# A change to a kernel

A Trainium2 kernel in raw Bass. Each change is traced through the code before it is run; then its result is given, and at the end why.

## The inputs

The reference program's inputs, by name, type and shape:

~~~text
x: float32 [50000, 128]
src: int32 [25000]
dst: int32 [25000]
edge_attr_128: float32 [25000, 128]
edge_weight: float32 [25000]
L0_gnn_lin_w: float32 [128, 128]
L0_gnn_att_src: float32 [1, 8, 16]
L0_gnn_att_dst: float32 [1, 8, 16]
L0_gnn_gat_bias: float32 [128]
L0_gnn_proj_w: float32 [128, 128]
L0_gnn_proj_b: float32 [128]
L0_gnn_ln_gamma: float32 [128]
L0_gnn_ln_beta: float32 [128]
L1_gnn_globals_g: float32 [1, 128]
L1_gnn_W_e_k: float32 [128, 128]
L1_gnn_W_e_b: float32 [128]
L1_gnn_eps: float32 [1, 1]
L1_gnn_W1: float32 [256, 512]
L1_gnn_b1: float32 [512]
L1_gnn_W2: float32 [512, 128]
L1_gnn_b2: float32 [128]
L2_gnn_factors: float32 [50000, 128]
L2_gnn_Wm: float32 [256, 128]
L2_gnn_bm: float32 [128]
L2_gnn_Wc: float32 [256, 128]
L2_gnn_bc: float32 [128]
L3_gnn_weight: float32 [128, 128]
L3_gnn_bias: float32 [1, 128]
L3_gnn_ln_gamma: float32 [128]
L3_gnn_ln_beta: float32 [128]
~~~

## The kernel

This version passes the check below. Parts that the changes do not touch are left out, as marked.

~~~python
import concourse.bass as bass
from concourse import mybir
from contextlib import ExitStack
F32, I32, BF16 = mybir.dt.float32, mybir.dt.int32, mybir.dt.bfloat16
ALU = mybir.AluOpType
ACT = mybir.ActivationFunctionType
P = 128
D = 128
N, E = 50000, 25000
HEADS, HD = 8, 16
HID = 512
SLOTS = 4
BLK = P * SLOTS
NBLK = 98
# ... lines 15 to 22 stand in the diff
LO = 256
LN_EPS = 1e-5
SKIP = 1.0e6
LOWEST = -3.0e38
class Tally:
    def __init__(self, eng, sem, per):
        self.eng, self.sem, self.per = eng, sem, per
    def begin(self, turn):
        self.base, self.n = turn * self.per, 0
    def inc(self, instruction):
        self.n += 1
        instruction.then_inc(self.sem, 1)
    def wait(self):
        self.eng.wait_ge(self.sem, self.base + self.n)
    def end(self):
        assert self.n == self.per, f"per must be {self.n}"
def tables(nc):
# ... lines 40 to 49 left out
def new_block(nc, ctx, sems):
    def zero():
        with nc.Block() as after:
            @after.gpsimd
            def _(pool):
                pool.dma_reset()
                for s in sems:
# ... lines 57 to 59 left out
def prepare(nc, a, w):
    with ExitStack() as c:
        loaded, folded, vec, step = (c.enter_context(nc.semaphore(n)) for n in
                                     ("w_loaded", "w_folded", "w_vec", "w_step"))
        ps = c.enter_context(nc.psum_tensor("w_ps", [P, 4, 512], F32))
        att = c.enter_context(nc.sbuf_tensor("w_att", [P, 2], F32))
# ... lines 66 to 84 left out
        def _(sp):
            for dst, src in loads:
                sp.dma_start(dst, src).then_inc(loaded, 16)
        @block.vector
        def _(dve):
            nc.vector.memset(w["eps"][:, :], LN_EPS)
            dve.wait_ge(loaded, 16 * len(loads))
            for k in range(2):
                nc.vector.tensor_scalar(attm[:, k * HEADS:(k + 1) * HEADS], w["hmask"][:, :], att[:, k:k + 1], None,
                                        ALU.mult).then_inc(vec, 1)
            nc.vector.tensor_scalar(w["eps1"][:, :], w["eps1"][:, :], 1.0, None, ALU.add).then_inc(step, 1)
# ... lines 96 to 98 left out
            nc.vector.tensor_tensor(w["b1"][:, :], ps[:, 2, 0:4], b1[:, :], ALU.add).then_inc(step, 1)
            dve.wait_ge(step, 2)
        @block.tensor
        def _(pe):
            pe.wait_ge(loaded, 16 * len(loads))
# ... lines 104 to 109 left out
def sort_edges(nc, a, w, t, which):
# ... lines 111 to 113 left out
    with ExitStack() as c:
        def sb(name, shape, dt=F32):
            return c.enter_context(nc.sbuf_tensor(f"s{which}_{name}", shape, dt))
        sems = []
        def sem(name):
            sems.append(c.enter_context(nc.semaphore(f"s{which}_{name}")))
            return sems[-1]
        srcc, dstc, keyi = sb("srcc", [P, TILES], I32), sb("dstc", [P, TILES], I32), sb("keyi", [P, 2, TILES], I32)
        rec = sb("rec", [P, TILES, 4])
# ... lines 123 to 136 left out
        loaded, vec, hots, counted, seeded, base_ok = (sem(n) for n in ("loaded", "vec", "hots", "counted", "seeded", "base"))
# ... lines 138 to 141 left out
        sems += sent
        block = new_block(nc, c, sems)
        @block.sync
        def _(sp):
            for dst, src in ((srcc[:, :], a["src_col"]), (dstc[:, :], a["dst_col"]), (rec[:, :, 2:4], a["rec_col"]),
                             (iota[:, :], a["iota"]), (iotap[:, :], a["iotap"]), (tri[:, :, :], a["tri"])):
                sp.dma_start(dst, src).then_inc(loaded, 16)
            sp.dma_start(out[EPAD:SROWS, :], a["sentinel"]).then_inc(loaded, 16)
            sp.sem_inc(rows_free, 1)
            with sp.Fori(0, STEPS) as i:
                sp.wait_ge(rows_free, i + 1)
                sp.dma_start(krow[:, :], row[:, bass.ds(i * BLK, BLK)].to_broadcast([P, BLK])).then_inc(rows_in, 16)
            sp.wait_ge(loaded, 16 * 7)
        @block.gpsimd
        def _(pool):
            limit = pool.to_reg(SROWS - 1)
            def scatter(g, u):
                pool.wait_ge(p4_ready, g + 1)
                pool.sem_inc(gate, 1)
                for j in range(SLOTS):
                    nc.gpsimd.indirect_dma_start(out, bass.IndirectOffsetOnAxis(ap=pos4[:, u, j:j + 1], axis=0),
                                                 rec4[:, u, j, :], None, bounds_check=limit,
                                                 oob_is_err=False).then_inc(sent[u], 16)
# ... lines 165 to 171 left out
        def _(dve):
            own = dve
            nc.vector.memset(zero[:, :], 0.0).then_inc(vec, 1)
            dve.wait_ge(loaded, 16 * 7)
            keys = dstc if which == "dst" else srcc
# ... lines 177 to 180 left out
            nc.vector.tensor_scalar(keyi[:, 1, :], keys[:, :], LO - 1, None, ALU.bitwise_and).then_inc(vec, 1)
# ... lines 182 to 193 left out
            dve.wait_ge(counted, SLOTS + TILES)
# ... lines 195 to 198 left out
            nc.vector.tensor_tensor(start[:, :, :], incl[:, :, :], cnt_ps[:, :, :], ALU.subtract).then_inc(vec, 1)
# ... lines 200 to 228 left out
            own.wait_ge(picked, TILES + 2)
# ... lines 230 to 233 left out
            def hand(g, u):
                nc.vector.tensor_copy(pos4[:, u, :], posi[:, bass.ds(g * SLOTS, SLOTS)])
                nc.vector.tensor_copy(rec4[:, u, :, :], rec[:, bass.ds(g * SLOTS, SLOTS), :]).then_inc(p4_ready, 1)
# ... lines 237 to 253 left out
        def _(pe):
# ... lines 255 to 274 left out
            nc.tensor.matmul(cnt_ps[:, :, :], w["ident"][:, :], start[:, :, :], start=True, stop=True).then_inc(seeded, 1)
            with pe.Fori(0, STEPS) as i:
                pe.wait_ge(hot_t, i + 1)
                for j in range(SLOTS):
# ... lines 279 to 284 left out
                    pe.wait_ge(hots, TILES + i * SLOTS + j + 1)
                    count_tile(j).then_inc(updated, 1)
AHEAD = 4
def done(eng, sem, g, before=0):
    eng.wait_ge(sem, g + (AHEAD + 1 - before))
def reused(eng, sem, value):
    if not (isinstance(value, int) and value == 0):
        eng.wait_ge(sem, value)
def pipelined(eng, stages, count, unroll):
    longest = max(lag for _, lag in stages)
    head = longest + unroll
    turns = (count - head) // unroll
    def step(tau, i):
        for stage, lag in stages:
            at = tau - lag
            if i is None:
                if 0 <= at < count:
                    stage(at, at // unroll, at % unroll)
            else:
                stage(i * unroll + at, i + at // unroll, at % unroll)
    for tau in range(head):
        step(tau, None)
    with eng.Fori(0, turns) as i:
        for u in range(unroll):
            step(head + u, i)
    for tau in range(head + turns * unroll, count + longest):
        step(tau, None)
class Phase:
# ... lines 313 to 315 left out
    def sb(self, name, shape, dt=F32):
        return self.ctx.enter_context(self.nc.sbuf_tensor(f"{self.name}_{name}", shape, dt))
    def ps(self, name, shape):
        return self.ctx.enter_context(self.nc.psum_tensor(f"{self.name}_{name}", shape, F32))
    def sem(self, name):
        self.all.append(self.ctx.enter_context(self.nc.semaphore(f"{self.name}_{name}")))
        return self.all[-1]
    def dma(self, w, n):
        first = sum(s in w["dma"] for s in self.all)
        self.all += w["dma"][first:first + n]
        return w["dma"][first:first + n]
    def sems(self, name, n):
        return [self.sem(f"{name}{k}") for k in range(n)]
    def step(self, *names):
        made = [self.sem(n) for n in names]
        self.steps += made
        return made
# ... lines 333 to 337 left out
def transposes4(nc, out, src, ident):
    for j in range(SLOTS):
        last = nc.tensor.transpose(out[:, j * P:(j + 1) * P], src[:, j, 0:D], ident[:, :])
    return last
# ... lines 342 to 344 left out
        last = nc.vector.bn_stats(st[:, j, :], src[:, j, 0:D])
# ... lines 346 to 349 left out
        last = nc.vector.bn_aggr(mv[:, j, :], st[:, j, :])
# ... lines 351 to 353 left out
        last = nc.scalar.activation(out[:, j, 0:D], src[:, j, 0:D], func, bias=shift(j), scale=scale(j))
    return last
def attention_inputs(nc, a, w, t):
    with ExitStack() as c:
        ph = Phase(nc, c, "A")
# ... lines 359 to 362 left out
        loaded, stored = ph.sems("loaded", 4), ph.dma(w, 4)
        s_stat, s_sd, s_rs, s_h, s_tr, s_hT, s_mm, s_o = ph.step("stat", "sd", "rs", "h", "tr", "hT", "mm", "o")
        ch1, ch2 = ph.sems("ch", 2)
        block = new_block(nc, c, ph.all)
        @block.sync
        def _(sp):
            ph.start(sp)
            def load(g, q, m):
                done(sp, s_h, g, 4)
                sp.dma_start(x[:, m], blocks4(a["x"], g * BLK)).then_inc(loaded[m], 16)
# ... lines 373 to 384 left out
        def _(dve):
            c1, c2 = Tally(dve, ch1, 1), Tally(dve, ch2, 1)
# ... lines 387 to 403 left out
            def evacuate(g, q, m):
                b = m % 2
                done(dve, s_mm, g)
                reused(dve, stored[m], q * 32)
                nc.vector.tensor_copy(o[:, m], psO[:, b, :, 0:AW]).then_inc(s_o, 1)
# ... lines 409 to 421 left out
            def evacuate(g, q, m):
                b = m % 2
                done(act, s_tr, g)
                done(act, s_mm, g, 2)
                nc.scalar.activation(hT[:, b], psT[:, b], ACT.Copy).then_inc(s_hT, 1)
# ... lines 427 to 442 left out
def attention_outputs(nc, a, w, t):
    with ExitStack() as c:
        ph = Phase(nc, c, "B")
        x, ga, xb = ph.sb("x", [P, 4, SLOTS, D]), ph.sb("ga", [P, 4, SLOTS, D]), ph.sb("xb", [P, 2, SLOTS, D])
# ... lines 447 to 450 left out
        loaded, stored = ph.sems("loaded", 4), ph.dma(w, 4)
        s_xb, s_tr, s_gT, s_mm, s_st1, s_sd1, s_rs1, s_y, s_st2, s_sd2, s_xo = ph.step(
            "xb", "tr", "gT", "mm", "st1", "sd1", "rs1", "y", "st2", "sd2", "xo")
        ch1, ch2, ch3, ch4 = ph.sems("ch", 4)
# ... lines 455 to 458 left out
            def load(g, q, m):
                done(sp, s_xb, g, 4)
                done(sp, s_tr, g, 4)
                sp.dma_start(ga[:, m], blocks4(t["gat"], g * BLK)).then_inc(loaded[m], 16)
                sp.dma_start(x[:, m], blocks4(a["x"], g * BLK)).then_inc(loaded[m], 16)
# ... lines 464 to 523 left out
            def evacuate(g, q, m):
                b = m % 2
                done(act, s_tr, g)
                done(act, s_mm, g, 2)
                nc.scalar.activation(gT[:, b], psT[:, b], ACT.Copy).then_inc(s_gT, 1)
# ... lines 529 to 543 left out
        def _(pe):
            def turn(g, q, m):
# ... lines 546 to 557 left out
def mlp(nc, a, w, t):
    with ExitStack() as c:
        ph = Phase(nc, c, "C")
# ... lines 561 to 564 left out
        loaded, stored = ph.sems("loaded", 4), ph.dma(w, 4)
# ... lines 566 to 568 left out
        ch1, ch2 = ph.sems("ch", 2)
        block = new_block(nc, c, ph.all)
        @block.sync
        def _(sp):
            ph.start(sp)
            def load(g, q, m):
                done(sp, s_xb, g, 4)
                done(sp, s_h, g, 4)
                done(sp, s_hh, g, 4)
                sp.dma_start(x[:, m], blocks4(t["x1"], g * BLK)).then_inc(loaded[m], 16)
                sp.dma_start(ag[:, m], blocks4(t["sum_dst"], g * BLK)).then_inc(loaded[m], 16)
# ... lines 580 to 595 left out
        def _(dve):
            c1, c2 = Tally(dve, ch1, 2), Tally(dve, ch2, 1)
# ... lines 598 to 602 left out
            def evacuate(g, q, m):
                b = m % 2
                done(dve, s_tr, g)
                done(dve, s_up, g, 2)
                nc.vector.tensor_copy(hT[:, b], psT[:, b]).then_inc(s_hT, 1)
# ... lines 608 to 625 left out
            def finish(g, q, m):
# ... lines 627 to 631 left out
                nc.vector.scalar_tensor_tensor(xo[:, m, :, D + 1:XW], mv[:, b, :, 0:1], -1.0, xo[:, m, :, D:D + 1], ALU.mult, ALU.mult).then_inc(s_xo, 1)
# ... lines 633 to 635 left out
        def _(act):
            def node(g, q, m):
                b = m % 2
                act.wait_ge(loaded[m], q * 32 + 32)
# ... lines 640 to 655 left out
        def _(pe):
            def turn(g, q, m):
# ... lines 658 to 660 left out
                transposes4(nc, psT[:, b], hh[:, b], w["ident"]).then_inc(s_tr, 1)
# ... lines 662 to 683 left out
def factor_update(nc, a, w, t):
    with ExitStack() as c:
        ph = Phase(nc, c, "D")
# ... lines 687 to 690 left out
        loaded, stored = ph.sems("loaded", 4), ph.dma(w, 4)
        s_h, s_xh, s_ta, s_th, s_aT, s_hT, s_mm, s_st, s_sd, s_xo = ph.step("h", "xh", "ta", "th", "aT", "hT", "mm", "st", "sd", "xo")
        ch1, ch2 = ph.sems("ch", 2)
        block = new_block(nc, c, ph.all)
        @block.sync
        def _(sp):
            ph.start(sp)
            def load(g, q, m):
                done(sp, s_xh, g, 4)
                done(sp, s_ta, g, 4)
                sp.dma_start(ag[:, m], blocks4(t["sum_src"], g * BLK)).then_inc(loaded[m], 16)
                sp.dma_start(x[:, m], blocks4(t["x2"], g * BLK)).then_inc(loaded[m], 16)
# ... lines 703 to 718 left out
        def _(dve):
            c1, c2 = Tally(dve, ch1, 3), Tally(dve, ch2, 1)
            def evacuate(g, q, m):
                b = m % 2
                done(dve, s_ta, g)
                done(dve, s_mm, g, 2)
                nc.vector.tensor_copy(aT[:, b], psA[:, b]).then_inc(s_aT, 1)
            def add(g, q, m):
# ... lines 727 to 734 left out
                c1.wait()
                c1.inc(nc.vector.scalar_tensor_tensor(xo[:, m, :, 0:D], o[:, b], 0.0, xh[:, m], ALU.max, ALU.add))
                c1.wait()
                stats4(ph, c1, xo[:, m], st[:, b], mv[:, b]).then_inc(s_st, 1)
                c1.end()
            def finish(g, q, m):
# ... lines 741 to 744 left out
                c2.wait()
                nc.vector.scalar_tensor_tensor(xo[:, m, :, D + 1:XW], mv[:, b, :, 0:1], -1.0, xo[:, m, :, D:D + 1], ALU.mult, ALU.mult).then_inc(s_xo, 1)
# ... lines 747 to 749 left out
        def _(act):
            def node(g, q, m):
                b = m % 2
                act.wait_ge(loaded[m], q * 32 + 32)
# ... lines 754 to 756 left out
            def evacuate(g, q, m):
                b = m % 2
                done(act, s_th, g)
                done(act, s_mm, g, 2)
                nc.scalar.activation(hT[:, b], psT[:, b], ACT.Copy).then_inc(s_hT, 1)
# ... lines 762 to 768 left out
        def _(pe):
            def turn_sums(g, q, m):
                b = m % 2
                pe.wait_ge(loaded[m], q * 32 + 32)
                done(pe, s_aT, g, 2)
                transposes4(nc, psA[:, b], ag[:, m], w["ident"]).then_inc(s_ta, 1)
            def turn(g, q, m):
# ... lines 776 to 778 left out
                transposes4(nc, psT[:, b], h[:, b], w["ident"]).then_inc(s_th, 1)
# ... lines 780 to 789 left out
def graph_output(nc, a, w, t, out):
    with ExitStack() as c:
        ph = Phase(nc, c, "E")
# ... lines 793 to 798 left out
        loaded, loaded_x, stored = ph.sems("loaded", 4), ph.sems("loaded_x", 4), ph.dma(w, 4)
        s_xb, s_tr, s_aT, s_mm, s_z, s_zm, s_e, s_st, s_ve, s_rs, s_nm, s_y, s_xo = ph.step(
            "xb", "tr", "aT", "mm", "z", "zm", "e", "st", "ve", "rs", "nm", "y", "xo")
        ch1, ch2 = ph.sems("ch", 2)
# ... lines 803 to 805 left out
        def _(sp):
            ph.start(sp)
            def load(g, q, m):
                done(sp, s_tr, g, 4)
                sp.dma_start(ag[:, m], blocks4(t["sum_src"], g * BLK)).then_inc(loaded[m], 16)
# ... lines 811 to 815 left out
        def _(pool):
            nc.gpsimd.memset(half[:, :], -0.5).then_inc(s_half, 1)
            pool.wait_ge(s_half, 1)
            def clip(g, q, m):
# ... lines 820 to 847 left out
        def _(dve):
            c1, c2 = Tally(dve, ch1, 2), Tally(dve, ch2, 1)
# ... lines 850 to 856 left out
            def elu(g, q, m):
# ... lines 858 to 864 left out
                c1.wait()
                stats4(ph, c1, u[:, b], st[:, b], mv[:, b]).then_inc(s_st, 1)
                c1.end()
            def scale(g, q, m):
                b = m % 2
                done(dve, s_rs, g)
                nc.vector.scalar_tensor_tensor(nm[:, b, :], mv[:, b, :, 0], -1.0, rs[:, b, :], ALU.mult, ALU.mult).then_inc(s_nm, 1)
            def add(g, q, m):
# ... lines 873 to 878 left out
                c2.wait()
# ... lines 880 to 883 left out
        def _(act):
            def evacuate(g, q, m):
                b = m % 2
                done(act, s_tr, g)
                done(act, s_mm, g, 2)
                nc.scalar.activation(aT[:, b], psT[:, b], ACT.Copy).then_inc(s_aT, 1)
            def exponential(g, q, m):
                b = m % 2
                done(act, s_z, g)
                done(act, s_st, g, 2)
                nc.scalar.activation(rz[:, b], z[:, b], ACT.Relu)
                done(act, s_zm, g)
                nc.scalar.activation(e[:, b], zm[:, b], ACT.Exp).then_inc(s_e, 1)
# ... lines 897 to 903 left out
        def _(pe):
            def turn(g, q, m):
                b = m % 2
                pe.wait_ge(loaded[m], q * 16 + 16)
                done(pe, s_aT, g, 2)
                transposes4(nc, psT[:, b], ag[:, m], w["ident"]).then_inc(s_tr, 1)
# ... lines 910 to 917 left out
def clear_sums(nc, t):
    with ExitStack() as c:
        zero = c.enter_context(nc.sbuf_tensor("z_zero", [P, 8 * D], F32))
        ready, cleared = c.enter_context(nc.semaphore("z_ready")), c.enter_context(nc.semaphore("z_cleared"))
# ... lines 922 to 926 left out
        def _(sp):
            sp.wait_ge(ready, 1)
            with sp.Fori(0, NPAD // (8 * P)) as i:
                for table in (t["sum_dst"], t["sum_src"]):
                    sp.dma_start(table[bass.ds(i * 8 * P, 8 * P), :].rearrange("(p j) d -> p (j d)", p=P),
                                 zero[:, :]).then_inc(cleared, 16)
            sp.wait_ge(cleared, 2 * 16 * (NPAD // (8 * P)))
class Edges(Phase):
    def __init__(self, nc, ctx, w, name, table, key, first, second, widths):
# ... lines 936 to 951 stand in the diff
                done(sp, s, g, 4)
            sp.dma_start(self.rec[:, m], self.table[bass.ds(g * BLK, BLK), :].rearrange("(j p) f -> p j f", p=P)).then_inc(self.loaded[m], 16)
            sp.dma_start(self.nxt[:, m], self.table[bass.ds(g * BLK + 1, BLK), self.key:self.key + 1].rearrange("(j p) f -> p (j f)", p=P),
# ... lines 955 to 980 stand in the diff
        self.nc.vector.memset(self.kr[:, 1, BLK:BLK + 1], -1.0)
        self.nc.vector.memset(self.sums[:, 1, BLK - 1:BLK], 0.0).then_inc(self.init, 1)
        dve.wait_ge(self.init, 1)
    def evacuate(self, dve):
        def stage(g, q, m):
            b = m % 2
            done(dve, self.s_back, g)
            reused(dve, self.scattered[(m + 2) % 4], (q + m // 2) * 16 * SLOTS)
            self.nc.vector.tensor_copy(self.rows[:, b], self.psB[:, :].rearrange("p (j d) -> p j d", j=SLOTS)).then_inc(self.s_rows, 1)
        return stage
    def run_pool(self, pool, tables, target, users):
        nc = self.nc
# ... lines 993 to 1022 stand in the diff
            done(pe, self.s_kr, g, 1)
            for j in range(SLOTS):
                last = self.nc.tensor.transpose(self.psK[:, j * P:(j + 1) * P],
                                                self.rec[:, m, j, self.key:self.key + 1].to_broadcast([P, P]), self.ident[:, :])
            last.then_inc(self.s_k, 1)
        return stage
    def back(self, pe):
        def stage(g, q, m):
            done(pe, self.s_scan, g)
            done(pe, self.s_rows, g, 1)
            for j in range(SLOTS):
                last = self.nc.tensor.transpose(self.psB[:, j * P:(j + 1) * P], self.sums[:, m % 2, j * P:(j + 1) * P], self.ident[:, :])
            last.then_inc(self.s_back, 1)
        return stage
    def key_copy(self, act):
        def stage(g, q, m):
            b = m % 2
            done(act, self.s_k, g)
            done(act, self.s_kr, g, 1)
            done(act, self.s_flag, g, 2)
            act.wait_ge(self.init, 1)
            self.nc.scalar.activation(self.kr[:, b, 0:1], self.kr[:, 1 - b, BLK:BLK + 1], ACT.Copy)
            self.nc.scalar.activation(self.kr[:, b, 1:BLK + 1], self.psK[:, :], ACT.Copy).then_inc(self.s_kr, 1)
        return stage
def message_edges(nc, a, w, t, layer):
    with ExitStack() as c:
        if layer == 1:
            ph = Edges(nc, c, w, "F1", t["by_dst"], 1, 0, 2, [XW, D])
            tables, target = [t["x1"], a["edge_attr"]], t["sum_dst"]
        elif layer == 2:
            ph = Edges(nc, c, w, "F2", t["by_src"], 0, 0, 1, [XW, D])
            tables, target = [t["x2"], a["factors"]], t["sum_src"]
        else:
            ph = Edges(nc, c, w, "F3", t["by_src"], 0, 1, None, [XW])
            tables, target = [t["x3"]], t["sum_src"]
        ph.ident = w["ident"]
        nt = len(tables)
        h = ph.sb("h", [P, 2, SLOTS, D])
        bT, hT, msg = ph.sb("bT", [P, 2, BLK]), ph.sb("hT", [P, 2, BLK]), ph.sb("msg", [P, 2, BLK])
        zc, zb, ex, den, num = (ph.sb(n, [P, 2, BLK]) for n in ("zc", "zb", "ex", "den", "num"))
        psE, psH, psZ = ph.ps("psE", [P, BLK]), ph.ps("psH", [P, BLK]), ph.ps("psZ", [P, 2, BLK])
        s_h, s_hw, s_te, s_bT, s_th, s_hT, s_z, s_zb, s_zc, s_ex = ph.step("h", "hw", "te", "bT", "th", "hT", "z", "zb", "zc", "ex")
        ch = ph.sem("ch")
        block = new_block(nc, c, ph.all)
# ... lines 1067 to 1073 stand in the diff
        @block.vector
        def _(dve):
            ph.clear(dve)
            c1 = Tally(dve, ch, 4)
            def operand(g, q, m):
                done(dve, s_te, g)
                done(dve, s_z, g, 2)
                nc.vector.tensor_copy(bT[:, m % 2], psE[:, :]).then_inc(s_bT, 1)
            def weigh(g, q, m):
                done(dve, s_h, g)
                nc.vector.tensor_tensor(h[:, m % 2], h[:, m % 2], ph.rec[:, m, :, 3:4].to_broadcast([P, SLOTS, D]), ALU.mult).then_inc(s_hw, 1)
            def clip(g, q, m):
                done(dve, s_zb, g)
                done(dve, s_ex, g, 2)
                nc.vector.tensor_scalar(zc[:, m % 2], zb[:, m % 2], 30.0, None, ALU.min).then_inc(s_zc, 1)
            def mish(g, q, m):
# ... lines 1090 to 1092 left out
                c1.begin(g)
                c1.inc(nc.vector.scalar_tensor_tensor(num[:, b], ex[:, b], 2.0, ex[:, b], ALU.add, ALU.mult))
                c1.wait()
                c1.inc(nc.vector.tensor_scalar(den[:, b], num[:, b], 2.0, None, ALU.add))
                c1.inc(nc.vector.tensor_tensor(num[:, b], num[:, b], zb[:, b], ALU.mult))
                c1.wait()
                c1.inc(nc.vector.reciprocal(den[:, b], den[:, b]))
                c1.wait()
                nc.vector.tensor_tensor(msg[:, b], num[:, b], den[:, b], ALU.mult).then_inc(ph.s_msg, 1)
                c1.end()
            def scan(g, q, m):
                b = m % 2
                done(dve, ph.s_msg if layer < 3 else s_z, g)
                done(dve, ph.s_flag, g)
                done(dve, ph.s_scan, g, 1)
# ... lines 1108 to 1135 stand in the diff
                done(act, s_z, g, 2)
                nc.scalar.activation(hT[:, m % 2], psH[:, :], ACT.Copy).then_inc(s_hT, 1)
            def message(g, q, m):
                done(act, s_z, g)
                done(act, ph.s_scan, g, 2)
# ... lines 1141 to 1159 stand in the diff
                transposes4(nc, psH[:, :], h[:, m % 2], w["ident"]).then_inc(s_th, 1)
            def product1(g, q, m):
# ... lines 1162 to 1168 stand in the diff
                                            stop=(j == SLOTS - 1))
                last.then_inc(s_z, 1)
            def product2(g, q, m):
                b = m % 2
                done(pe, s_bT, g)
                done(pe, s_hT, g)
                done(pe, ph.s_msg, g, 2)
                nc.tensor.matmul(psZ[:, b], w["wm"][:, 0, :], hT[:, b], start=True, stop=False)
                nc.tensor.matmul(psZ[:, b], w["wm"][:, 1, :], bT[:, b], start=False, stop=True).then_inc(s_z, 1)
            def turn_weighed(g, q, m):
                done(pe, s_hw, g)
                done(pe, ph.s_scan, g, 2)
# ... lines 1181 to 1202 stand in the diff
        ch1, ch2, ch3 = ph.sems("ch", 3)
        block = new_block(nc, c, ph.all)
        def heads(x):
            return x.unsqueeze(3).to_broadcast([P, SLOTS, HEADS, HD])
        def split(x):
            return x.rearrange("p j (h f) -> p j h f", h=HEADS)
# ... lines 1209 to 1249 stand in the diff
                done(dve, s_m, g)
                done(dve, s_r, g, 2)
# ... lines 1252 to 1273 stand in the diff
                b = m % 2
                done(dve, ph.s_back, g)
# ... lines 1276 to 1307 stand in the diff
                done(pe, s_v, g)
                done(pe, s_m, g, 1)
                ph.apart(pe)
                for j in range(SLOTS):
                    last = nc.tensor.transpose(psV[0:HEADS, j * P:(j + 1) * P], v[:, m % 2, j, :], w["ident"][:, :])
                last.then_inc(s_vT, 1)
            def turn_maximum(g, q, m):
                done(pe, s_m, g)
                done(pe, s_lm, g, 1)
                ph.apart(pe)
                for j in range(SLOTS):
                    last = nc.tensor.transpose(psS[:, j, :], m_[:, m % 2, 1 + j * P:1 + (j + 1) * P], w["ident"][0:HEADS, 0:HEADS])
                last.then_inc(s_mT, 1)
            def turn_rows(g, q, m):
                b = m % 2
# ... lines 1323 to 1333 stand in the diff
                done(pe, ph.s_rows, g, 1)
                for j in range(SLOTS):
# ... lines 1336 to 1342 stand in the diff
        def sb(name, shape):
            return c.enter_context(nc.sbuf_tensor("k_" + name, shape, F32))
        w = {n: sb(n, [P, k]) for n, k in (
            ("ident", P), ("hmask", HEADS), ("wl", AW), ("proj", D), ("c0", D), ("g0", D), ("be0", D), ("we", D), ("bee", 1),
            ("eps1", 1), ("eps", 1), ("w1", HID), ("b1", 4), ("b2", D), ("bm", 1), ("bc", D), ("w3", D), ("b3", D),
# ... lines 1348 to 1354 stand in the diff
        sort_edges(nc, a, w, t, "src")
        attention_inputs(nc, a, w, t)
        attention_edges(nc, a, w, t)
        attention_outputs(nc, a, w, t)
        message_edges(nc, a, w, t, 1)
        mlp(nc, a, w, t)
# ... lines 1361 to 1364 left out
def kernel(**inputs):
# ... lines 1366 to 1369 left out
    def rows(x, count, fill=0):
# ... lines 1371 to 1379 left out
    rec = np.zeros((EPAD, 2), np.float32)
# ... lines 1381 to 1407 left out
~~~

## The check

Each version is built for the chip and then run in the instruction-level simulator with its race detector on. The run must end, and the outputs must be finite and agree with the reference within bounds. A version can fail by a data race, a semaphore race, a deadlock, NaN or inf, wrong values, a read of memory that it has not written, or a refusal by the build. The simulator fills memory that was never written with NaN and refuses most reads of bytes that still belong to an earlier tile.

## Change 1, to the kernel above

~~~diff
--- before.py
+++ after.py
@@ -15,8 +15,8 @@
 NPAD = NBLK * BLK
 TILES = 196
 EPAD = TILES * P
-GROUPS = 50
-SROWS = (GROUPS + 2) * BLK + 16
+GROUPS = TILES // SLOTS
+SROWS = EPAD + 16
 PAD_ROWS = SROWS - EPAD
 AW = D + 2 * HEADS
 XW = D + 2
@@ -936,16 +936,16 @@
         super().__init__(nc, ctx, name)
         self.table, self.key, self.fields = table, key, (first, second)
         self.rec, self.nxt = self.sb("rec", [P, 4, SLOTS, 4]), self.sb("nxt", [P, 4, SLOTS])
-        self.index = self.sb("index", [P, 4, 3, SLOTS], I32)
+        self.index, self.goal = self.sb("index", [P, 4, 2, SLOTS], I32), self.sb("goal", [P, 4, SLOTS], I32)
         self.same = self.sb("same", [P, 4, SLOTS])
-        self.got = [self.sb(f"got{k}", [P, 2, SLOTS, n]) for k, n in enumerate(widths)]
+        self.got = [self.sb(f"got{k}", [P, 4, SLOTS, n]) for k, n in enumerate(widths)]
         self.kr, self.flag = self.sb("kr", [P, 2, BLK + 1]), self.sb("flag", [P, 2, BLK])
         self.sums, self.rows = self.sb("sums", [P, 2, BLK]), self.sb("rows", [P, 2, SLOTS, D])
         self.psK, self.psB = self.ps("psK", [P, BLK]), self.ps("psB", [P, BLK])
-        self.loaded, self.gathered, self.scattered = self.sems("loaded", 4), self.dma(w, 2), self.dma(w, 4)
+        self.loaded, self.gathered, self.scattered = self.sems("loaded", 4), self.dma(w, 4), self.dma(w, 4)
         self.own, self.init = self.sem("own"), self.sem("init")
-        self.s_idx, self.s_k, self.s_kr, self.s_flag, self.s_msg, self.s_scan, self.s_back, self.s_rows = self.step(
-            "idx", "k", "kr", "flag", "msg", "scan", "back", "rows")
+        self.s_idx, self.s_goal, self.s_k, self.s_kr, self.s_flag, self.s_msg, self.s_scan, self.s_back, self.s_rows = self.step(
+            "idx", "goal", "k", "kr", "flag", "msg", "scan", "back", "rows")
     def load(self, sp, users):
         def stage(g, q, m):
             for s in users:
@@ -955,26 +955,30 @@
                          allow_slow_non_contiguous=True).then_inc(self.loaded[m], 16)
         return stage
     def indices(self, dve):
+        def stage(g, q, m):
+            dve.wait_ge(self.loaded[m], q * 32 + 32)
+            reused(dve, self.gathered[m], q * 16 * SLOTS * sum(f is not None for f in self.fields))
+            for k, field in enumerate(self.fields):
+                if field is not None:
+                    last = self.nc.vector.tensor_copy(self.index[:, m, k], self.rec[:, m, :, field])
+            last.then_inc(self.s_idx, 1)
+        return stage
+    def goals(self, dve):
         nc, tally = self.nc, Tally(dve, self.own, 1)
         def stage(g, q, m):
-            dve.wait_ge(self.loaded[m], q * 32 + 32)
             reused(dve, self.scattered[m], q * 16 * SLOTS)
-            done(dve, self.s_idx, g, 1)
             tally.begin(g)
-            for k, field in enumerate(self.fields):
-                if field is not None:
-                    nc.vector.tensor_copy(self.index[:, m, k], self.rec[:, m, :, field])
             tally.inc(nc.vector.tensor_tensor(self.same[:, m], self.nxt[:, m], self.rec[:, m, :, self.key], ALU.is_equal))
             tally.wait()
-            nc.vector.scalar_tensor_tensor(self.index[:, m, 2], self.same[:, m], SKIP, self.rec[:, m, :, self.key],
-                                           ALU.mult, ALU.add).then_inc(self.s_idx, 1)
+            nc.vector.scalar_tensor_tensor(self.goal[:, m], self.same[:, m], SKIP, self.rec[:, m, :, self.key],
+                                           ALU.mult, ALU.add).then_inc(self.s_goal, 1)
             tally.end()
         return stage
-    def flags(self, dve):
+    def flags(self, dve, user):
         def stage(g, q, m):
             b = m % 2
             done(dve, self.s_kr, g)
-            done(dve, self.s_scan, g, 2)
+            done(dve, user, g, 2)
             self.nc.vector.tensor_tensor(self.flag[:, b], self.kr[:, b, 1:BLK + 1], self.kr[:, b, 0:BLK], ALU.is_equal).then_inc(self.s_flag, 1)
         return stage
     def clear(self, dve):
@@ -993,30 +997,29 @@
         limits = [pool.to_reg(x.shape[0] - 1) for x in tables]
         last = pool.to_reg(NPAD - 1)
         def gather(g, q, m):
-            b = m % 2
             done(pool, self.s_idx, g)
             for s in users:
-                done(pool, s, g, 2)
+                done(pool, s, g, 4)
             self.apart(pool)
             for k, x in enumerate(tables):
                 for j in range(SLOTS):
-                    nc.gpsimd.indirect_dma_start(self.got[k][:, b, j, :], None, x,
+                    nc.gpsimd.indirect_dma_start(self.got[k][:, m, j, :], None, x,
                                                  bass.IndirectOffsetOnAxis(ap=self.index[:, m, k, j:j + 1], axis=0),
-                                                 bounds_check=limits[k], oob_is_err=True).then_inc(self.gathered[b], 16)
+                                                 bounds_check=limits[k], oob_is_err=True).then_inc(self.gathered[m], 16)
         def scatter(g, q, m):
             done(pool, self.s_rows, g)
+            done(pool, self.s_goal, g)
             self.apart(pool)
             for j in range(SLOTS):
-                nc.gpsimd.indirect_dma_start(target, bass.IndirectOffsetOnAxis(ap=self.index[:, m, 2, j:j + 1], axis=0),
+                nc.gpsimd.indirect_dma_start(target, bass.IndirectOffsetOnAxis(ap=self.goal[:, m, j:j + 1], axis=0),
                                              self.rows[:, m % 2, j, :], None, bounds_check=last, oob_is_err=False
                                              ).then_inc(self.scattered[m], 16)
-        pipelined(pool, [(gather, 0), (scatter, 2)], GROUPS, 4)
-        for b in range(2):
-            pool.wait_ge(self.gathered[b], 16 * SLOTS * len(tables) * (GROUPS // 2))
+        pipelined(pool, [(gather, 0), (scatter, 6)], GROUPS, 4)
         for m in range(4):
+            pool.wait_ge(self.gathered[m], 16 * SLOTS * len(tables) * ((GROUPS + 3 - m) // 4))
             pool.wait_ge(self.scattered[m], 16 * SLOTS * ((GROUPS + 3 - m) // 4))
     def arrived(self, eng, q, m, tables):
-        eng.wait_ge(self.gathered[m % 2], (2 * q + m // 2 + 1) * 16 * SLOTS * tables)
+        eng.wait_ge(self.gathered[m], (q + 1) * 16 * SLOTS * tables)
     def key_rows(self, pe):
         def stage(g, q, m):
             pe.wait_ge(self.loaded[m], q * 32 + 32)
@@ -1067,7 +1070,7 @@
         @block.sync
         def _(sp):
             ph.start(sp)
-            pipelined(sp, [(ph.load(sp, [ph.s_idx, ph.s_k] + ([s_hw] if layer == 3 else [])), 0)], GROUPS, 4)
+            pipelined(sp, [(ph.load(sp, [ph.s_idx, ph.s_goal, ph.s_k] + ([s_hw] if layer == 3 else [])), 0)], GROUPS, 4)
         @block.gpsimd
         def _(pool):
             ph.run_pool(pool, tables, target, [s_h] + ([s_te] if nt == 2 else []))
@@ -1108,28 +1111,31 @@
                 done(dve, ph.s_back, g, 2)
                 nc.vector.tensor_tensor_scan(ph.sums[:, b], ph.flag[:, b], msg[:, b] if layer < 3 else psZ[:, b],
                                              ph.sums[:, 1 - b, BLK - 1:BLK], ALU.mult, ALU.add).then_inc(ph.s_scan, 1)
-            index, flags, evacuate = ph.indices(dve), ph.flags(dve), ph.evacuate(dve)
+            index, goal, flags, evacuate = ph.indices(dve), ph.goals(dve), ph.flags(dve, ph.s_scan), ph.evacuate(dve)
             if layer == 1:
-                stages = [(index, 0), (mish, 2), (scan, 2), (operand, 1), (flags, 1), (clip, 1), (evacuate, 2)]
+                stages = [(index, 0), (operand, 2), (clip, 3), (evacuate, 5), (flags, 3), (goal, 3), (mish, 4), (scan, 4)]
             elif layer == 2:
-                stages = [(index, 0), (scan, 2), (operand, 1), (flags, 1), (evacuate, 2)]
+                stages = [(index, 0), (operand, 2), (scan, 4), (evacuate, 5), (flags, 3), (goal, 3)]
             else:
-                stages = [(index, 0), (scan, 2), (weigh, 1), (flags, 1), (evacuate, 2)]
+                stages = [(index, 0), (weigh, 2), (scan, 4), (evacuate, 5), (flags, 3), (goal, 3)]
             pipelined(dve, stages, GROUPS, 4)
         @block.scalar
         def _(act):
             def node(g, q, m):
                 b = m % 2
                 ph.arrived(act, q, m, nt)
-                x = ph.got[0][:, b]
+                x = ph.got[0][:, m]
                 done(act, {1: s_z, 2: s_th, 3: s_z}[layer], g, 2)
                 normalise4(nc, h[:, b], x, lambda j: x[:, j, D:D + 1], lambda j: x[:, j, D + 1:XW], ACT.Relu).then_inc(s_h, 1)
-            def exponential(g, q, m):
+            def argument(g, q, m):
                 b = m % 2
                 done(act, s_z, g)
                 done(act, ph.s_msg, g, 2)
                 nc.scalar.activation(zb[:, b], psZ[:, b], ACT.Identity, bias=w["bee"][:, :]).then_inc(s_zb, 1)
+            def exponential(g, q, m):
+                b = m % 2
                 done(act, s_zc, g)
+                done(act, ph.s_msg, g, 2)
                 nc.scalar.activation(ex[:, b], zc[:, b], ACT.Exp).then_inc(s_ex, 1)
             def evacuate(g, q, m):
                 done(act, s_th, g)
@@ -1141,19 +1147,18 @@
                 nc.scalar.activation(msg[:, m % 2], psZ[:, m % 2], ACT.Relu, bias=w["bm"][:, :]).then_inc(ph.s_msg, 1)
             keys = ph.key_copy(act)
             if layer == 1:
-                stages = [(keys, 0), (node, 1), (exponential, 1)]
+                stages = [(exponential, 4), (argument, 3), (keys, 3), (node, 1)]
             elif layer == 2:
-                stages = [(keys, 0), (node, 1), (evacuate, 1), (message, 1)]
+                stages = [(evacuate, 2), (keys, 3), (message, 3), (node, 1)]
             else:
-                stages = [(keys, 0), (node, 1)]
+                stages = [(keys, 3), (node, 1)]
             pipelined(act, stages, GROUPS, 4)
         @block.tensor
         def _(pe):
             def turn(g, q, m):
-                b = m % 2
                 ph.arrived(pe, q, m, nt)
                 done(pe, s_bT, g, 1)
-                transposes4(nc, psE[:, :], ph.got[1][:, b], w["ident"]).then_inc(s_te, 1)
+                transposes4(nc, psE[:, :], ph.got[1][:, m], w["ident"]).then_inc(s_te, 1)
             def turn_node(g, q, m):
                 done(pe, s_h, g)
                 done(pe, s_hT, g, 1)
@@ -1162,7 +1167,7 @@
                 b = m % 2
                 done(pe, s_bT, g)
                 done(pe, s_h, g)
-                done(pe, s_ex, g, 2)
+                done(pe, s_zb, g, 2)
                 nc.tensor.matmul(psZ[:, b], w["we"][:, :], bT[:, b], start=True, stop=False)
                 for j in range(SLOTS):
                     last = nc.tensor.matmul(psZ[:, b, j * P:(j + 1) * P], h[:, b, j, :], w["ident"][:, :], start=False,
@@ -1181,22 +1186,22 @@
                 transposes4(nc, psZ[:, m % 2], h[:, m % 2], w["ident"]).then_inc(s_z, 1)
             keys, back = ph.key_rows(pe), ph.back(pe)
             if layer == 1:
-                stages = [(keys, 0), (back, 2), (turn, 1), (product1, 1)]
+                stages = [(back, 5), (product1, 2), (keys, 2), (turn, 1)]
             elif layer == 2:
-                stages = [(keys, 0), (back, 2), (turn, 1), (turn_node, 1), (product2, 1)]
+                stages = [(back, 5), (product2, 3), (turn_node, 2), (keys, 2), (turn, 1)]
             else:
-                stages = [(keys, 0), (back, 2), (turn_weighed, 1)]
+                stages = [(back, 5), (turn_weighed, 3), (keys, 2)]
             pipelined(pe, stages, GROUPS, 4)
 def attention_edges(nc, a, w, t):
     with ExitStack() as c:
         ph = Edges(nc, c, w, "F0", t["by_dst"], 1, 0, 1, [AW, AW])
         ph.ident = w["ident"]
-        pre, lg, v = ph.sb("pre", [P, 2, 2, SLOTS, HEADS]), ph.sb("lg", [P, 2, 2, SLOTS, HEADS]), ph.sb("v", [P, 2, SLOTS, HEADS])
+        pre, lg, v = ph.sb("pre", [P, 2, 2, SLOTS, HEADS]), ph.sb("lg", [P, 4, 2, SLOTS, HEADS]), ph.sb("v", [P, 2, SLOTS, HEADS])
         pen, m_ = ph.sb("pen", [HEADS, 2, BLK]), ph.sb("m", [HEADS, 2, BLK + 1])
-        d, r, dsum = ph.sb("d", [HEADS, 2, 2, BLK]), ph.sb("r", [HEADS, 2, BLK]), ph.sb("dsum", [HEADS, 2, BLK])
-        lm, p_ = ph.sb("lm", [P, 2, 2, SLOTS, HEADS]), ph.sb("p", [P, 2, 2, SLOTS, HEADS])
+        d, r, dsum = ph.sb("d", [HEADS, 2, 2, BLK]), ph.sb("r", [HEADS, 4, BLK]), ph.sb("dsum", [HEADS, 2, BLK])
+        lm, p_ = ph.sb("lm", [P, 2, 2, SLOTS, HEADS]), ph.sb("p", [P, 4, 2, SLOTS, HEADS])
         phs, rS = ph.sb("phs", [P, 2, SLOTS, D]), ph.sb("rS", [P, 2, BLK])
-        dn, rd, t1, t2 = ph.sb("dn", [P, 2, SLOTS, HEADS]), ph.sb("rd", [P, 2, SLOTS, HEADS]), ph.sb("t1", [P, 2, SLOTS, D]), ph.sb("t2", [P, 2, SLOTS, D])
+        dn, rd, t1, t2 = ph.sb("dn", [P, 2, SLOTS, HEADS]), ph.sb("rd", [P, 2, SLOTS, HEADS]), ph.sb("t1", [P, 4, SLOTS, D]), ph.sb("t2", [P, 2, SLOTS, D])
         psV, psP, psR, psM = ph.ps("psV", [P, BLK]), ph.ps("psP", [P, BLK]), ph.ps("psR", [P, BLK]), ph.ps("psM", [P, BLK])
         psS, psD = ph.ps("psS", [P, SLOTS, HEADS]), ph.ps("psD", [P, SLOTS, HEADS])
         s_v, s_vT, s_m, s_d, s_r, s_mT, s_lm, s_p, s_ph, s_mm, s_rS = ph.step("v", "vT", "m", "d", "r", "mT", "lm", "p", "phs", "mm", "rS")
@@ -1209,41 +1214,41 @@
         @block.sync
         def _(sp):
             ph.start(sp)
-            pipelined(sp, [(ph.load(sp, [ph.s_idx, ph.s_k]), 0)], GROUPS, 4)
+            pipelined(sp, [(ph.load(sp, [ph.s_idx, ph.s_goal, ph.s_k]), 0)], GROUPS, 4)
         @block.gpsimd
         def _(pool):
-            ph.run_pool(pool, [t["att"], t["att"]], t["gat"], [ph.s_rows])
+            ph.run_pool(pool, [t["att"], t["att"]], t["gat"], [s_ph])
         @block.vector
         def _(dve):
             nc.vector.memset(m_[:, 1, BLK:BLK + 1], 0.0)
             nc.vector.memset(dsum[:, 1, BLK - 1:BLK], 0.0)
             ph.clear(dve)
-            c1, c2, c3 = Tally(dve, ch1, 3), Tally(dve, ch2, 1), Tally(dve, ch3, 2)
+            c1, c2, c3 = Tally(dve, ch1, 2), Tally(dve, ch2, 2), Tally(dve, ch3, 2)
             def logits(g, q, m):
                 b = m % 2
                 ph.arrived(dve, q, m, 2)
                 done(dve, s_vT, g, 2)
                 done(dve, s_lm, g, 2)
                 c1.begin(g)
-                ga, gb = ph.got[0][:, b], ph.got[1][:, b]
+                ga, gb = ph.got[0][:, m], ph.got[1][:, m]
                 nc.vector.tensor_tensor(pre[:, b, 0], ga[:, :, D:D + HEADS], gb[:, :, D + HEADS:AW], ALU.add)
                 c1.inc(nc.vector.tensor_tensor(pre[:, b, 1], gb[:, :, D:D + HEADS], gb[:, :, D + HEADS:AW], ALU.add))
                 c1.wait()
-                c1.inc(nc.vector.scalar_tensor_tensor(lg[:, b].rearrange("p k j h -> p (k j h)"), pre[:, b].rearrange("p k j h -> p (k j h)"), 0.2,
-                                               pre[:, b].rearrange("p k j h -> p (k j h)"), ALU.mult, ALU.max))
+                c1.inc(nc.vector.scalar_tensor_tensor(lg[:, m].rearrange("p k j h -> p (k j h)"), pre[:, b].rearrange("p k j h -> p (k j h)"), 0.2,
+                                                      pre[:, b].rearrange("p k j h -> p (k j h)"), ALU.mult, ALU.max))
                 c1.wait()
-                nc.vector.tensor_tensor(v[:, b], lg[:, b, 0], lg[:, b, 1], ALU.max).then_inc(s_v, 1)
-                done(dve, ph.s_flag, g)
-                done(dve, ph.s_scan, g, 2)
-                c1.inc(nc.vector.tensor_scalar(pen[:, b], ph.flag[0:HEADS, b], 1.0, -LOWEST, ALU.subtract, ALU.mult))
-                c1.wait()
+                nc.vector.tensor_tensor(v[:, b], lg[:, m, 0], lg[:, m, 1], ALU.max).then_inc(s_v, 1)
                 c1.end()
             def maximum(g, q, m):
                 b = m % 2
+                done(dve, ph.s_flag, g)
+                done(dve, s_d, g, 2)
+                c2.begin(g)
+                c2.inc(nc.vector.tensor_scalar(pen[:, b], ph.flag[0:HEADS, b], 1.0, -LOWEST, ALU.subtract, ALU.mult))
                 done(dve, s_vT, g)
                 done(dve, s_mT, g, 2)
                 done(dve, s_m, g, 1)
-                c2.begin(g)
+                c2.wait()
                 nc.vector.tensor_copy(m_[:, b, 0:1], m_[:, 1 - b, BLK:BLK + 1])
                 nc.vector.tensor_tensor_scan(m_[:, b, 1:BLK + 1], pen[:, b], psV[0:HEADS, :], m_[:, 1 - b, BLK:BLK + 1],
                                              ALU.add, ALU.max).then_inc(s_m, 1)
@@ -1252,22 +1257,28 @@
                 c2.inc(nc.vector.tensor_tensor(d[:, b, 0], m_[:, b, 0:BLK], m_[:, b, 1:BLK + 1], ALU.subtract))
                 c2.wait()
                 nc.vector.tensor_tensor(d[:, b, 1], d[:, b, 0], pen[:, b], ALU.add).then_inc(s_d, 1)
+                c2.end()
+            def exponents(g, q, m):
+                b = m % 2
                 done(dve, s_mT, g)
                 done(dve, s_p, g, 2)
                 for k in range(2):
-                    last = nc.vector.tensor_tensor(lm[:, b, k], lg[:, b, k], psS[:, :, :], ALU.subtract)
+                    last = nc.vector.tensor_tensor(lm[:, b, k], lg[:, m, k], psS[:, :, :], ALU.subtract)
                 last.then_inc(s_lm, 1)
+            def weighed(g, q, m):
+                b = m % 2
                 done(dve, s_p, g)
                 done(dve, s_mm, g, 2)
-                nc.vector.tensor_tensor(split(phs[:, b]), split(ph.got[0][:, b, :, 0:D]), heads(p_[:, b, 0]), ALU.mult).then_inc(s_ph, 1)
-                c2.end()
+                done(dve, ph.s_rows, g, 4)
+                nc.vector.tensor_tensor(split(t1[:, m]), split(ph.got[1][:, m, :, 0:D]), heads(p_[:, m, 1]), ALU.mult)
+                nc.vector.tensor_tensor(split(phs[:, b]), split(ph.got[0][:, m, :, 0:D]), heads(p_[:, m, 0]), ALU.mult).then_inc(s_ph, 1)
             def scan(g, q, m):
                 b = m % 2
                 done(dve, s_mm, g)
                 done(dve, s_rS, g)
                 done(dve, ph.s_scan, g, 1)
                 done(dve, ph.s_back, g, 2)
-                nc.vector.tensor_tensor_scan(dsum[:, b], r[:, b], psP[0:HEADS, :], dsum[:, 1 - b, BLK - 1:BLK], ALU.mult, ALU.add)
+                nc.vector.tensor_tensor_scan(dsum[:, b], r[:, m], psP[0:HEADS, :], dsum[:, 1 - b, BLK - 1:BLK], ALU.mult, ALU.add)
                 nc.vector.tensor_tensor_scan(ph.sums[:, b], rS[:, b], psM[:, :], ph.sums[:, 1 - b, BLK - 1:BLK],
                                              ALU.mult, ALU.add).then_inc(ph.s_scan, 1)
             def finish(g, q, m):
@@ -1276,32 +1287,32 @@
                 done(dve, ph.s_rows, g, 1)
                 reused(dve, ph.scattered[(m + 2) % 4], (q + m // 2) * 16 * SLOTS)
                 c3.begin(g)
-                nc.vector.tensor_tensor(dn[:, b], psD[:, :, :], p_[:, b, 1], ALU.add)
-                c3.inc(nc.vector.tensor_tensor(split(t1[:, b]), split(ph.got[1][:, b, :, 0:D]), heads(p_[:, b, 1]), ALU.mult))
+                nc.vector.tensor_tensor(dn[:, b], psD[:, :, :], p_[:, m, 1], ALU.add)
+                c3.inc(nc.vector.tensor_tensor(t2[:, b], t1[:, m], ph.psB[:, :].rearrange("p (j d) -> p j d", j=SLOTS), ALU.add))
                 c3.wait()
-                nc.vector.reciprocal(rd[:, b], dn[:, b])
-                c3.inc(nc.vector.tensor_tensor(t2[:, b], t1[:, b], ph.psB[:, :].rearrange("p (j d) -> p j d", j=SLOTS), ALU.add))
+                c3.inc(nc.vector.reciprocal(rd[:, b], dn[:, b]))
                 c3.wait()
                 nc.vector.tensor_tensor(split(ph.rows[:, b]), split(t2[:, b]), heads(rd[:, b]), ALU.mult).then_inc(ph.s_rows, 1)
                 c3.end()
-            pipelined(dve, [(ph.indices(dve), 0), (scan, 2), (ph.flags(dve), 1), (logits, 1), (finish, 2), (maximum, 1)], GROUPS, 4)
+            pipelined(dve, [(ph.indices(dve), 0), (exponents, 3), (finish, 5), (logits, 1), (ph.flags(dve, s_d), 2), (maximum, 2), (weighed, 3),
+                            (ph.goals(dve), 3), (scan, 4)], GROUPS, 4)
         @block.scalar
         def _(act):
             def decay(g, q, m):
                 b = m % 2
                 done(act, s_d, g)
-                done(act, ph.s_scan, g, 2)
-                nc.scalar.activation(r[:, b], d[:, b, 1], ACT.Exp).then_inc(s_r, 1)
+                done(act, ph.s_scan, g, 4)
+                nc.scalar.activation(r[:, m], d[:, b, 1], ACT.Exp).then_inc(s_r, 1)
             def weights(g, q, m):
                 b = m % 2
                 done(act, s_lm, g)
-                done(act, ph.s_rows, g, 2)
-                nc.scalar.activation(p_[:, b], lm[:, b], ACT.Exp).then_inc(s_p, 1)
+                done(act, ph.s_rows, g, 4)
+                nc.scalar.activation(p_[:, m], lm[:, b], ACT.Exp).then_inc(s_p, 1)
             def spread(g, q, m):
                 done(act, s_mm, g)
                 done(act, ph.s_scan, g, 2)
                 nc.scalar.activation(rS[:, m % 2], psR[:, :], ACT.Copy).then_inc(s_rS, 1)
-            pipelined(act, [(ph.key_copy(act), 0), (decay, 1), (weights, 1), (spread, 1)], GROUPS, 4)
+            pipelined(act, [(ph.key_copy(act), 2), (weights, 3), (decay, 3), (spread, 4)], GROUPS, 4)
         @block.tensor
         def _(pe):
             def turn_logits(g, q, m):
@@ -1323,11 +1334,11 @@
                 done(pe, s_r, g)
                 done(pe, ph.s_scan, g, 1)
                 done(pe, s_rS, g, 1)
-                nc.tensor.matmul(psR[:, :], w["expand"][:, :], r[:, b], start=True, stop=True)
+                nc.tensor.matmul(psR[:, :], w["expand"][:, :], r[:, m], start=True, stop=True)
                 done(pe, s_ph, g)
                 transposes4(nc, psM[:, :], phs[:, b], w["ident"])
                 for j in range(SLOTS):
-                    last = nc.tensor.transpose(psP[0:HEADS, j * P:(j + 1) * P], p_[:, b, 0, j, :], w["ident"][:, :])
+                    last = nc.tensor.transpose(psP[0:HEADS, j * P:(j + 1) * P], p_[:, m, 0, j, :], w["ident"][:, :])
                 last.then_inc(s_mm, 1)
             def back(g, q, m):
                 done(pe, ph.s_scan, g)
@@ -1336,7 +1347,7 @@
                     nc.tensor.transpose(ph.psB[:, j * P:(j + 1) * P], ph.sums[:, m % 2, j * P:(j + 1) * P], w["ident"][:, :])
                     last = nc.tensor.transpose(psD[:, j, :], dsum[:, m % 2, j * P:(j + 1) * P], w["ident"][0:HEADS, 0:HEADS])
                 last.then_inc(ph.s_back, 1)
-            pipelined(pe, [(ph.key_rows(pe), 0), (back, 2), (turn_logits, 1), (turn_maximum, 1), (turn_rows, 1)], GROUPS, 4)
+            pipelined(pe, [(back, 5), (turn_rows, 4), (turn_logits, 1), (ph.key_rows(pe), 1), (turn_maximum, 2)], GROUPS, 4)
 def program(nc, a, out):
     t = tables(nc)
     with ExitStack() as c:
@@ -1348,7 +1359,7 @@
             ("g3", D), ("be3", D))}
         w["expand"] = sb("expand", [HEADS, P])
         w["w2"], w["wm"], w["wc"] = sb("w2", [P, 4, D]), sb("wm", [P, 2, D]), sb("wc", [P, 2, D])
-        w["dma"] = [c.enter_context(nc.semaphore(f"pool_dma{k}")) for k in range(6)]
+        w["dma"] = [c.enter_context(nc.semaphore(f"pool_dma{k}")) for k in range(8)]
         prepare(nc, a, w)
         clear_sums(nc, t)
         sort_edges(nc, a, w, t, "dst")
~~~

### Trace

1. The diff in order.
- Constants: `GROUPS` 50 → 196 // 4 = 49; `SROWS` 26640 → 25088 + 16 = 25104; `PAD_ROWS` 1552 → 16.
- `Edges`: `index` loses its third plane. New `goal` [P,4,SLOTS] I32. `got` goes from 2 to 4 buffers, `gathered` from 2 to 4 semaphores. New step semaphore `s_goal`.
- `indices` is split into `indices` and `goals`; `flags` takes its reuse semaphore as an argument.
- `run_pool`: gather uses slot m and waits users at 4; scatter moves to lag 6 and waits `s_goal`.
- Message layers: new lags and orders, `argument` split from `exponential`, and `product1` waits `s_zb` instead of `s_ex`.
- Attention: `lg`, `r`, `p_`, `t1` get 4 buffers. `pen` moves to `maximum`, `exponents` and `weighed` split off, the `t1` product moves into `weighed`; tallies and lags change.
- `w["dma"]` 6 → 8.

2. Counts. 49·512 = 25088 = EPAD, so the groups cover the table exactly. The last `nxt` load, g = 48, reads rows 24577..25088; row 25088 is the first sentinel row, written by `out[EPAD:SROWS, :]`. The building of `a["sentinel"]` is left out; `PAD_ROWS` is still SROWS − EPAD = 16. Reads stop inside 25104.

3. `pipelined` with 49. Pool: longest 6, head 10, turns 39 // 4 = 9, loop tau 10..45, tail 46..54, so the last scatter is 48. Vector: longest 5, head 9, turns 10, loop 9..48, tail 49..53. Scalar with 4: head 8, turns 10, tail 48..52. Sync: head 4, turns 11, tail 48. Final pool waits (49+3−m)//4 give 13, 12, 12, 12, which matches g mod 4 over 0..48.

4. DMA semaphores. `self.dma(w, 4)` twice takes 0..3 and then 4..7 of 8; `first` counts those already in `self.all`. Can a later gather satisfy `arrived` early? The value is (q+1)·64·tables on `gathered[m]`. Gather g+4 first waits users at 4, meaning item g of `s_h`/`s_te`, or `s_ph`; each follows its reader's `arrived`. `indices(g)` waits q·64·fields before gather g exists. Fields are 2, 2, 1 and 2, equal to the tables. The waits are exact.

5. `goals`. It no longer waits `loaded`. Does it read `rec` and `nxt` unordered? `indices` for the same g runs three turns earlier on the Vector queue and waits `loaded[m]` at q·32+32. The next load into slot m waits `s_goal` of g through the users list in all four phases. `goal[m]` is rewritten after `scattered[m]` ≥ q·64. Tally per 1: one inc, base g. Scatter waits `s_goal`. Ordered. In layer 3 `weigh` reads `rec` too, and `s_hw` is among the users.

6. Layer 1 progress. At turn T, Scalar runs exponential(T−4), argument(T−3), keys(T−3), node(T−1); they need clip, product1, key_rows and gather items, all at T−1 or earlier. Tensor runs back(T−5) after scan at T−1, product1(T−2) after operand(T−2) at T, key_rows(T−2) after kr(T−3) at T, turn(T−1) after operand(T−2). Vector's operand needs turn at T−1. clip(T−3) needs argument at T, evacuate(T−5) needs back at T and scatter(T−7) at T−1, flags needs keys at T, mish needs exponential at T. No edge returns within T.

7. Layer 1 buffers. `product1` now starts on `psZ[:, b]` after `s_zb` of g−2. Does anything else read that bank? `exponential` reads `zc` and `mish` reads `zb`; only `argument` reads psZ in this layer. `zb[b]` is overwritten after `s_msg` g−2, covering clip and mish. `zc[b]` is guarded by `s_ex` g−2, `ex[b]` by the added `done(act, ph.s_msg, g, 2)`. The first waits of `mish` are left out and not altered.

8. Layers 2 and 3. Layer 2: Tensor back, product2(T−3), turn_node(T−2), keys, turn. Scalar evacuate(T−2) needs turn_node at T, keys(T−3) follows, message needs product2 at T. product2 needs hT and bT from T−1. Tensor keys(T−2) needs Scalar keys, which need turn_node, earlier on Tensor. No cycle. Layer 3: node(T−1) waits s_z(T−3), turn_weighed at T, which needs `s_hw` from T−1. Closed.

9. Attention progress. Tensor order: back(T−5), turn_rows(T−4), turn_logits(T−1), keys(T−1), turn_maximum(T−2). turn_rows needs r, scan, rS and ph, all from T−1. turn_logits needs v(T−1) and m(T−2), both Vector at T. Vector maximum(T−2) needs vT(T−2), from T−1, and flags needs keys on Scalar at T, fed by s_k of T−1. `logits(g)` waits `s_lm` g−2, which is exponents at that same turn, listed before logits. weighed(T−3) needs weights at T, needing exponents earlier. scan(T−4) needs turn_rows and spread at T. Does pool block? finish(g) needs scatter(g−2), behind gather(g+4), which needs `s_ph` g, weighed at turn g+3, before finish at g+5. All advance.

10. Attention reuse. Flag is now read only by `pen`, ahead of `s_d`, so `flags(dve, s_d)` at g−2 suffices; `pen` itself is guarded the same way. `lg[m]`: last read by exponents(g−4), and by `v`, guarded by `s_lm` at 2. `r[m]`: read by turn_rows and by the scan, guarded by `s_scan` at 4. `p_[m]`: last reader finish, guarded by `s_rows` at 4. `phs` by `s_mm` at 2. `d[b,1]` by `s_r` at 2. `got[m]`: logits and both products precede the `s_ph` increment, the user.

11. Same-engine reads after writes. The Trainium skill's Vector page warns that its pipeline flush does not make such a read safe, so each needs a wait. `t1[m]` from weighed is read in finish: finish waits `s_back`, which follows scan, then `s_mm`, then `s_ph`, incremented by the instruction behind the `t1` product on the FIFO Vector queue. `lg` in exponents: `s_mT` follows `s_m`, `s_vT`, `s_v`. `pen`: `c2.wait()` at base+1 before the scan; d0 makes two, per 2. `c1`: pre and lg, per 2. `c3`: t2, reciprocal, per 2; `dn` is ahead of t2, whose wait precedes the reciprocal.

12. PSUM and space. Banks are unchanged: eight in attention, six in messages. psV is released by `s_m`, psS by `s_lm`, psP/psM by `s_scan`, psR by `s_rS`, psB/psD by `s_rows`. Both products and t2 take at most one PSUM input. Attention buffers total about 90 KiB a partition, well below 208 KiB.

13. Weighing: no fault was met. The riskiest new access is finish's read of `t1[:, m]`, written two turns earlier and closed by `done(dve, ph.s_back, g)`; next is `psZ` reuse, closed by `done(pe, s_zb, g, 2)`. What remains is the unseen sentinel construction and the body of `apart`. The forecast is a pass.

Verdict before the run: it passes the check (chance of passing: 86 in 100).

### Result

The version passed the check.

## Why change 1 passed

A near version deadlocked:

~~~text
DeadlockException: Deadlock detected!
simulate(): machine quiescent with 6 timeline(s) still parked — deadlock:
  Core 0: DVE waits for an instruction of its own.
  The program has branches, so an instruction said to be still to come may never run.
  Core 0: DVE is stuck at I-2616 (TensorTensor, kernel.py:982): F0_scan (Sem174) is 4 and must be >= 5. DVE I-2644 (TensorScalarPtr, kernel.py:1282) would add 1, but comes 18 instructions after this wait, on the same engine; 12 more instructions would add to it.
[cut]
~~~

From that version to this one:

~~~diff
--- before.py
+++ after.py
@@ -975,9 +975,9 @@
             tally.end()
         return stage
-    def flags(self, dve):
+    def flags(self, dve, user):
         def stage(g, q, m):
             b = m % 2
             done(dve, self.s_kr, g)
-            done(dve, self.s_scan, g, 2)
+            done(dve, user, g, 2)
             self.nc.vector.tensor_tensor(self.flag[:, b], self.kr[:, b, 1:BLK + 1], self.kr[:, b, 0:BLK], ALU.is_equal).then_inc(self.s_flag, 1)
         return stage
@@ -1112,5 +1112,5 @@
                 nc.vector.tensor_tensor_scan(ph.sums[:, b], ph.flag[:, b], msg[:, b] if layer < 3 else psZ[:, b],
                                              ph.sums[:, 1 - b, BLK - 1:BLK], ALU.mult, ALU.add).then_inc(ph.s_scan, 1)
-            index, goal, flags, evacuate = ph.indices(dve), ph.goals(dve), ph.flags(dve), ph.evacuate(dve)
+            index, goal, flags, evacuate = ph.indices(dve), ph.goals(dve), ph.flags(dve, ph.s_scan), ph.evacuate(dve)
             if layer == 1:
                 stages = [(index, 0), (operand, 2), (clip, 3), (evacuate, 5), (flags, 3), (goal, 3), (mish, 4), (scan, 4)]
@@ -1295,5 +1295,5 @@
                 nc.vector.tensor_tensor(split(ph.rows[:, b]), split(t2[:, b]), heads(rd[:, b]), ALU.mult).then_inc(ph.s_rows, 1)
                 c3.end()
-            pipelined(dve, [(ph.indices(dve), 0), (exponents, 3), (finish, 5), (logits, 1), (ph.flags(dve), 2), (maximum, 2), (weighed, 3),
+            pipelined(dve, [(ph.indices(dve), 0), (exponents, 3), (finish, 5), (logits, 1), (ph.flags(dve, s_d), 2), (maximum, 2), (weighed, 3),
                             (ph.goals(dve), 3), (scan, 4)], GROUPS, 4)
         @block.scalar
~~~

The easiest place to break was the reuse wait of `flags` on the Vector queue in attention. Stages run in listed order: `flags` at lag 2 precedes `scan` at lag 4. In turn T, `flags` handles item T−2, and a reuse distance of 2 asks for item T−4. On `s_scan` that is `scan(T-4)`, which comes later in the same turn on the same in-order queue.

The near version had that wait. At T = 4, `flags(2)` needs 2 + 4 + 1 − 2 = 5. The message shows `F0_scan` at 4, needing 5, with DVE I-2644 able to add 1 but 18 instructions behind the wait.

`ph.flags(dve, s_d)` removes it: `s_d` for item T−4 comes from `maximum` at turn T−2. It still protects the data. The printed reader of `flag` in attention is the `pen` instruction, and `c2.wait()` follows it before `s_d` is incremented.

In the kernel before the change, `flags` at lag 1 with `scan` at lag 2 asked for item T−3, scanned in turn T−1, so the `s_scan` wait was harmless there. The rule, that a queue cannot pass a wait whose increment lies behind it, is shown by the message; the lags come from the code. Behaviour on a chip is not run.

The trace in hindsight. The forecast was right. Step 10 decided it, but only for memory: "`flags(dve, s_d)` at g−2 suffices". Step 9 tested progress yet gave `flags` only its `keys` wait, so the reuse wait, the one that hung the near version, was never run against stage order; "All advance" holds, with that edge unproved on the page. The result settles the open doubts about the sentinel rows, the body of `apart` and the first waits of `mish`, all on left-out lines, for the simulator only. The preset of 4 in the step semaphores also rests on left-out code; the near version's message agrees with it.

To carry over. When a change alters pipeline lags or stage order, recompute for every reuse wait which turn and list position produces the awaited item, above all when the producer is a later stage on the same engine.
